# Start-up schedule: activation-table preload on the Scalar queue, and interleaving of the feature transposes with the input-projection matmuls on the Tensor queue

A Trainium2 kernel in raw Bass, reviewed for correctness before it was run.

## The reference

~~~python
import numpy as np
import jax
import jax.numpy as jnp
def _softmax(x, axis=-1):
    return jax.nn.softmax(x, axis=axis)
def _gelu(x):
    return jax.nn.gelu(x, approximate=True)
def _silu(x):
    return jax.nn.silu(x)
def _sigmoid(x):
    return jax.nn.sigmoid(x)
def _layernorm(x, axis=-1, eps=1e-05):
    m = jnp.mean(x, axis=axis, keepdims=True)
    v = jnp.var(x, axis=axis, keepdims=True)
    return (x - m) / jnp.sqrt(v + eps)
def _scatter_add(tgt, idx, src, axis=0):
    return tgt.at[idx].add(src)
def _segment_sum(src, seg, n):
    return jax.ops.segment_sum(src, seg, n)
kernel_name = 'mk_lm_tower_d1_tok_ids256_r4_ffdf00'
def setup_inputs(seed: int=0):
    np.random.seed(seed)
    _w = jnp.asarray
    def _rec_inputs():
        import jax
        import jax.numpy as jnp
        _rk = jax.random.key(seed)
        x = jax.random.randint(jax.random.fold_in(_rk, 1), (2, 2048), 0, 75, jnp.int32)
        mask_BS_i0_1 = jnp.where(jnp.ones((2, 2048), dtype=bool), 0, 1).astype(jnp.int32)
        itok_BS_0_299 = jax.random.randint(jax.random.fold_in(_rk, 22), (2, 2048), 0, 75, jnp.int32)
        return (x, mask_BS_i0_1, itok_BS_0_299)
    x, mask_BS_i0_1, itok_BS_0_299 = _rec_inputs()
    def _L0_tok_setup():
        import jax, jax.numpy as jnp
        import numpy as np
        NUM_SKILLS = 75
        EMB_SIZE = 64
        CURVE_DIM = 64
        B, S = (128, 200)
        def _running_counts(q, r):
            b, s = q.shape
            rows = jnp.arange(b)
            valid = (q >= 0) & (q < NUM_SKILLS)
            idx = jnp.clip(q, 0, NUM_SKILLS - 1)
            def step(carry, xs):
                att, cor = carry
                it, rt, vt = xs
                att = att.at[rows, it].add(vt.astype(jnp.int32))
                cor = cor.at[rows, it].add((rt * vt).astype(jnp.int32))
                return ((att, cor), (att[rows, it], cor[rows, it]))
            init = (jnp.zeros((b, NUM_SKILLS), jnp.int32), jnp.zeros((b, NUM_SKILLS), jnp.int32))
            xs = (idx.T, r.T, valid.T)
            _, (a_t, c_t) = jax.lax.scan(step, init, xs)
            return (a_t.T.astype(jnp.float32), c_t.T.astype(jnp.float32), valid)
        key = jax.random.key(seed)
        ks = jax.random.split(key, 11)
        d3 = CURVE_DIM // 3
        dm = d3 + CURVE_DIM % 3
        return {'q': jax.random.randint(ks[0], (B, S), 0, NUM_SKILLS, dtype=jnp.int32), 'r': jax.random.randint(ks[1], (B, S), 0, 2, dtype=jnp.int32), 'qry': jax.random.randint(ks[2], (B, S), 0, NUM_SKILLS, dtype=jnp.int32), 'skill_w': jax.random.normal(ks[3], (d3,), jnp.float32), 'skill_b': jax.random.normal(ks[4], (d3,), jnp.float32), 'att_w': jax.random.normal(ks[5], (d3,), jnp.float32), 'att_b': jax.random.normal(ks[6], (d3,), jnp.float32), 'mast_w': jax.random.normal(ks[7], (dm,), jnp.float32), 'mast_b': jax.random.normal(ks[8], (dm,), jnp.float32), 'proj_w': jax.random.normal(ks[9], (EMB_SIZE, CURVE_DIM), jnp.float32) * 0.05, 'proj_b': jax.random.normal(ks[10], (EMB_SIZE,), jnp.float32)}
    _L0_tok_all = _L0_tok_setup()
    _L0_tok_in = {k: v for k, v in _L0_tok_all.items() if k in ('skill_w', 'skill_b', 'att_w', 'att_b', 'mast_w', 'mast_b', 'proj_w', 'proj_b')}
    del _L0_tok_all
    def _L0_attn_setup():
        import jax, jax.numpy as jnp
        import numpy as np
        B, S, DIM = (8, 1024, 64)
        DI, K, N, R = (128, 2, 16, 16)
        key = jax.random.key(seed)
        ks = jax.random.split(key, 10)
        s = 0.02
        return {'x': jax.random.normal(ks[0], (B, S, DIM), jnp.float32), 'W_in': jax.random.normal(ks[1], (2 * DI, DIM), jnp.float32) * s, 'conv_w': jax.random.normal(ks[2], (DI, DI), jnp.float32) * s, 'conv_b': jax.random.normal(ks[3], (DI,), jnp.float32) * s, 'x_proj_w': jax.random.normal(ks[4], (K, R + 2 * N, DI), jnp.float32) * s, 'dt_w': jax.random.normal(ks[5], (K, DI, R), jnp.float32) * s, 'dt_b': jax.random.normal(ks[6], (K, DI), jnp.float32) * s, 'A_logs': jax.random.uniform(ks[7], (K * DI, N), jnp.float32), 'Ds': jnp.ones((K * DI,), jnp.float32), 'ln_w': jnp.ones((DI,), jnp.float32), 'ln_b': jnp.zeros((DI,), jnp.float32), 'W_out': jax.random.normal(ks[8], (DIM, DI), jnp.float32) * s}
    _L0_attn_all = _L0_attn_setup()
    _L0_attn_in = {k: v for k, v in _L0_attn_all.items() if k in ('W_in', 'conv_w', 'conv_b', 'x_proj_w', 'dt_w', 'dt_b', 'A_logs', 'Ds', 'ln_w', 'ln_b', 'W_out')}
    del _L0_attn_all
    def _L0_ffn_setup():
        import jax, jax.numpy as jnp
        import numpy as np
        B, T, IN_DIM = (64, 64, 64)
        HID, OUT_DIM = (128, 64)
        N_LAYERS, N_EXPERTS, N_SHARED = (2, 16, 1)
        key = jax.random.key(seed)
        ks = jax.random.split(key, 10)
        s = 0.02
        x = jax.random.normal(ks[0], (B, T, IN_DIM), dtype=jnp.float32)
        route_id = jax.random.randint(ks[1], (B,), 0, N_EXPERTS)
        Wi = jax.random.normal(ks[2], (HID, IN_DIM), dtype=jnp.float32) * s
        bi = jnp.zeros((HID,), dtype=jnp.float32)
        Wr = jax.random.normal(ks[3], (N_LAYERS, N_EXPERTS, HID, HID), dtype=jnp.float32) * s
        br = jax.random.normal(ks[4], (N_LAYERS, N_EXPERTS, HID), dtype=jnp.float32) * s
        Ws = jax.random.normal(ks[5], (N_LAYERS, N_SHARED, HID, HID), dtype=jnp.float32) * s
        bs = jax.random.normal(ks[6], (N_LAYERS, N_SHARED, HID), dtype=jnp.float32) * s
        Wo = jax.random.normal(ks[7], (OUT_DIM, HID), dtype=jnp.float32) * s
        bo = jnp.zeros((OUT_DIM,), dtype=jnp.float32)
        return {'x': x, 'route_id': route_id, 'Wi': Wi, 'bi': bi, 'Wr': Wr, 'br': br, 'Ws': Ws, 'bs': bs, 'Wo': Wo, 'bo': bo}
    _L0_ffn_all = _L0_ffn_setup()
    _L0_ffn_in = {k: v for k, v in _L0_ffn_all.items() if k in ('route_id', 'Wi', 'bi', 'Wr', 'br', 'Ws', 'bs', 'Wo', 'bo')}
    del _L0_ffn_all
    return {'x': x, 'mask_BS_i0_1': mask_BS_i0_1, 'itok_BS_0_299': itok_BS_0_299, 'L0_tok_skill_w': _L0_tok_in['skill_w'], 'L0_tok_skill_b': _L0_tok_in['skill_b'], 'L0_tok_att_w': _L0_tok_in['att_w'], 'L0_tok_att_b': _L0_tok_in['att_b'], 'L0_tok_mast_w': _L0_tok_in['mast_w'], 'L0_tok_mast_b': _L0_tok_in['mast_b'], 'L0_tok_proj_w': _L0_tok_in['proj_w'], 'L0_tok_proj_b': _L0_tok_in['proj_b'], 'L0_attn_W_in': _L0_attn_in['W_in'], 'L0_attn_conv_w': _L0_attn_in['conv_w'], 'L0_attn_conv_b': _L0_attn_in['conv_b'], 'L0_attn_x_proj_w': _L0_attn_in['x_proj_w'], 'L0_attn_dt_w': _L0_attn_in['dt_w'], 'L0_attn_dt_b': _L0_attn_in['dt_b'], 'L0_attn_A_logs': _L0_attn_in['A_logs'], 'L0_attn_Ds': _L0_attn_in['Ds'], 'L0_attn_ln_w': _L0_attn_in['ln_w'], 'L0_attn_ln_b': _L0_attn_in['ln_b'], 'L0_attn_W_out': _L0_attn_in['W_out'], 'L0_ffn_route_id': _L0_ffn_in['route_id'], 'L0_ffn_Wi': _L0_ffn_in['Wi'], 'L0_ffn_bi': _L0_ffn_in['bi'], 'L0_ffn_Wr': _L0_ffn_in['Wr'], 'L0_ffn_br': _L0_ffn_in['br'], 'L0_ffn_Ws': _L0_ffn_in['Ws'], 'L0_ffn_bs': _L0_ffn_in['bs'], 'L0_ffn_Wo': _L0_ffn_in['Wo'], 'L0_ffn_bo': _L0_ffn_in['bo']}
def reference(x, mask_BS_i0_1, itok_BS_0_299, L0_tok_skill_w, L0_tok_skill_b, L0_tok_att_w, L0_tok_att_b, L0_tok_mast_w, L0_tok_mast_b, L0_tok_proj_w, L0_tok_proj_b, L0_attn_W_in, L0_attn_conv_w, L0_attn_conv_b, L0_attn_x_proj_w, L0_attn_dt_w, L0_attn_dt_b, L0_attn_A_logs, L0_attn_Ds, L0_attn_ln_w, L0_attn_ln_b, L0_attn_W_out, L0_ffn_route_id, L0_ffn_Wi, L0_ffn_bi, L0_ffn_Wr, L0_ffn_br, L0_ffn_Ws, L0_ffn_bs, L0_ffn_Wo, L0_ffn_bo):
    import jax
    import jax.numpy as jnp
    def _L0_tok_ref(q, r, qry, skill_w, skill_b, att_w, att_b, mast_w, mast_b, proj_w, proj_b):
        import jax, jax.numpy as jnp
        import numpy as np
        NUM_SKILLS = 75
        EMB_SIZE = 64
        CURVE_DIM = 64
        B, S = (128, 200)
        def _running_counts(q, r):
            b, s = q.shape
            rows = jnp.arange(b)
            valid = (q >= 0) & (q < NUM_SKILLS)
            idx = jnp.clip(q, 0, NUM_SKILLS - 1)
            def step(carry, xs):
                att, cor = carry
                it, rt, vt = xs
                att = att.at[rows, it].add(vt.astype(jnp.int32))
                cor = cor.at[rows, it].add((rt * vt).astype(jnp.int32))
                return ((att, cor), (att[rows, it], cor[rows, it]))
            init = (jnp.zeros((b, NUM_SKILLS), jnp.int32), jnp.zeros((b, NUM_SKILLS), jnp.int32))
            xs = (idx.T, r.T, valid.T)
            _, (a_t, c_t) = jax.lax.scan(step, init, xs)
            return (a_t.T.astype(jnp.float32), c_t.T.astype(jnp.float32), valid)
        attempts, correct, valid = _running_counts(q, r)
        mastery = correct / jnp.maximum(attempts, 1.0)
        skill_f = q.astype(jnp.float32)
        s_enc = skill_f[..., None] * skill_w + skill_b
        n_enc = attempts[..., None] * att_w + att_b
        m_enc = mastery[..., None] * mast_w + mast_b
        tup = jnp.concatenate([s_enc, n_enc, m_enc], axis=-1)
        traj = jnp.einsum('bsc,ec->bse', tup, proj_w) + proj_b
        return jnp.where(valid[..., None], traj, 0.0)
    def _L0_attn_ref(x, W_in, conv_w, conv_b, x_proj_w, dt_w, dt_b, A_logs, Ds, ln_w, ln_b, W_out):
        import jax, jax.numpy as jnp
        import numpy as np
        B, S, DIM = (8, 1024, 64)
        DI, K, N, R = (128, 2, 16, 16)
        Bb, L, dim = x.shape
        K_, DI_, R_ = dt_w.shape
        N_ = A_logs.shape[-1]
        xz = x @ W_in.T
        xx, z = jnp.split(xz, 2, axis=-1)
        z = jax.nn.silu(z)
        xx = jnp.einsum('ed,bld->bel', conv_w, xx) + conv_b[None, :, None]
        xx = jax.nn.silu(xx)
        xs = jnp.stack([xx, jnp.flip(xx, axis=-1)], axis=1)
        x_dbl = jnp.einsum('bkdl,kcd->bkcl', xs, x_proj_w)
        dts, Bs, Cs = jnp.split(x_dbl, [R_, R_ + N_], axis=2)
        dts = jnp.einsum('bkrl,kdr->bkdl', dts, dt_w)
        A = -jnp.exp(A_logs.astype(jnp.float32)).reshape(K_, DI_, N_)
        Dvec = Ds.astype(jnp.float32).reshape(K_, DI_)
        delta = jax.nn.softplus(dts + dt_b[None, :, :, None])
        dT = jnp.moveaxis(delta, -1, 0)
        uT = jnp.moveaxis(xs, -1, 0)
        BsT = jnp.moveaxis(Bs, -1, 0)
        CsT = jnp.moveaxis(Cs, -1, 0)
        def step(h, inp):
            dt, ut, bt, ct = inp
            h = jnp.exp(dt[..., None] * A) * h + (dt * ut)[..., None] * bt[:, :, None, :]
            y = jnp.einsum('bkdn,bkn->bkd', h, ct)
            return (h, y)
        h0 = jnp.zeros((Bb, K_, DI_, N_), jnp.float32)
        _, ysT = jax.lax.scan(step, h0, (dT, uT, BsT, CsT))
        out_y = jnp.moveaxis(ysT, 0, -1) + Dvec[None, :, :, None] * xs
        y = out_y[:, 0] + jnp.flip(out_y[:, 1], axis=-1)
        y = jnp.swapaxes(y, 1, 2)
        mu = y.mean(-1, keepdims=True)
        var = y.var(-1, keepdims=True)
        y = (y - mu) / jnp.sqrt(var + 1e-05) * ln_w + ln_b
        y = y * z
        return y @ W_out.T
    def _L0_ffn_ref(x, route_id, Wi, bi, Wr, br, Ws, bs, Wo, bo):
        import jax, jax.numpy as jnp
        import numpy as np
        B, T, IN_DIM = (64, 64, 64)
        HID, OUT_DIM = (128, 64)
        N_LAYERS, N_EXPERTS, N_SHARED = (2, 16, 1)
        flat = x.reshape(-1, x.shape[-1])
        n_tok = flat.shape[0]
        route = jnp.repeat(route_id, n_tok // route_id.shape[0])
        h = jax.nn.relu(flat @ Wi.T + bi)
        n_layers, n_experts = (Wr.shape[0], Wr.shape[1])
        for l in range(n_layers):
            shared = (jnp.einsum('nd,shd->snh', h, Ws[l]) + bs[l][:, None, :]).mean(axis=0)
            routed = jnp.zeros_like(h)
            for e in range(n_experts):
                ye = h @ Wr[l, e].T + br[l, e]
                routed = routed + jnp.where((route == e)[:, None], ye, 0.0)
            h = jax.nn.relu(shared + routed + h)
        out = h @ Wo.T + bo
        return out.reshape(*x.shape[:-1], out.shape[-1])
    h = _L0_tok_ref(x, mask_BS_i0_1, itok_BS_0_299, L0_tok_skill_w, L0_tok_skill_b, L0_tok_att_w, L0_tok_att_b, L0_tok_mast_w, L0_tok_mast_b, L0_tok_proj_w, L0_tok_proj_b)
    h = h + _L0_attn_ref(_layernorm(h, axis=-1), L0_attn_W_in, L0_attn_conv_w, L0_attn_conv_b, L0_attn_x_proj_w, L0_attn_dt_w, L0_attn_dt_b, L0_attn_A_logs, L0_attn_Ds, L0_attn_ln_w, L0_attn_ln_b, L0_attn_W_out)
    h = h + _L0_ffn_ref(_layernorm(h, axis=-1), L0_ffn_route_id, L0_ffn_Wi, L0_ffn_bi, L0_ffn_Wr, L0_ffn_br, L0_ffn_Ws, L0_ffn_bs, L0_ffn_Wo, L0_ffn_bo)
    return h
_drawn_inputs = setup_inputs
def setup_inputs(seed=0):
    import zlib
    import numpy as np
    out = dict(_drawn_inputs(seed))
    spreads = {'L0_attn_Ds': (1.0, 0.6),
     'L0_attn_ln_w': (1.0, 0.6),
     'L0_attn_ln_b': (0.0, 0.8),
     'L0_ffn_bi': (0.0, 0.8),
     'L0_ffn_bo': (0.0, 0.8)}
    factors = {'L0_tok_skill_b': 3.161,
     'L0_tok_att_b': 3.801,
     'L0_tok_mast_b': 3.344,
     'L0_attn_W_in': 8.0,
     'L0_attn_conv_w': 8.0,
     'L0_attn_conv_b': 8.0,
     'L0_attn_x_proj_w': 8.0,
     'L0_attn_dt_w': 8.0,
     'L0_attn_dt_b': 8.0,
     'L0_attn_A_logs': 8.0,
     'L0_attn_W_out': 8.0,
     'L0_ffn_Wi': 8.0,
     'L0_ffn_Wr': 8.0,
     'L0_ffn_br': 8.0,
     'L0_ffn_Ws': 8.0,
     'L0_ffn_bs': 8.0,
     'L0_ffn_Wo': 8.0}
    for name, (base, spread) in spreads.items():
        noise = np.random.default_rng([zlib.crc32(name.encode()), seed]).standard_normal(out[name].shape)
        drawn = base * np.exp(spread * noise) if base else spread * noise
        out[name] = jnp.asarray(drawn.astype(out[name].dtype))
    for name, factor in factors.items():
        out[name] = (out[name] * factor).astype(out[name].dtype)
    return out
~~~

## The kernel before

This version passed the check below.

Parts that the change does not touch are left out, as marked.

~~~python
from contextlib import ExitStack
import concourse.bass as bass
from concourse import mybir
F32 = mybir.dt.float32
BF16 = mybir.dt.bfloat16
I32 = mybir.dt.int32
U16 = mybir.dt.uint16
ALU = mybir.AluOpType
ACT = mybir.ActivationFunctionType
AX = mybir.AxisListType
ds = bass.ds
B, L = 2, 2048
NSK = 75
E = 64
DI = 128
K = 2
N = 16
R = 16
HID = 128
NX = 16
NL = 2
NR = 64
TG = B * L // NR
T = B * L
NC = T // 128
CB = L // 128
CH = 1024
HC = 512
SL = 256
NSEG = B * K * (L // CH)
UN = 4
IT = N // UN
NF = 4
FR = 3 * 3 * NF
BR = 96
BCR = 112
EPS = 1e-5
BIG = 1e17
Q = T // HC
GQ = HC // TG
CF = {}
# ... lines 42 to 46 left out
CFW = _at
CBF = {"tri": (0, 128), "ind": (128, 128 + CB * CB), "ident": (128 + CB * CB, 256 + CB * CB)}
CBW = 256 + CB * CB
CHN = ["conv_b", "dt_b0", "dt_b1", "d0", "d1", "ln_w", "ln_b", "bi", "bo"]
# ... lines 51 to 53 left out
def bass_lm_tower(nc, tok, consts, constb, cmask, chan, tokm, projt, wint, convt, xbc, xdt, dtw, alog, wout, wit, ws, wo,
                  wr, brb, route, routeb, wsum, out):
    with ExitStack() as ctx:
        def sb(name, shape, dt=F32):
            return ctx.enter_context(nc.sbuf_tensor(name, shape, dt))
        def sem(name):
            return ctx.enter_context(nc.semaphore(name))
        ps = ctx.enter_context(nc.psum_tensor("ps", [128, 8, 512], F32))
# ... lines 62 to 111 left out
        GC = 3 * 128
# ... lines 113 to 166 left out
            "carry_saved", "p_done", "sum_done", "y_taken"))
        q_sq, q_var, q_ln, q_rs, q_t1, q_t, q_o, q_h1 = (sem(n) for n in (
            "y_squared", "y_var", "y_ln", "y_rstd", "y_scaled", "y_gated", "o_ready", "h1_ready"))
        q_sq2, q_var2, q_ln2, q_rs2, q_hn, q_w, q_f0, q_l0, q_f1, q_l1, q_f2, q_wo, q_out = (
            sem(n) for n in ("h1_squared", "h1_var", "h1_ln", "h1_rstd", "h1_normed", "wi_ready", "f0_ready",
                             "l0_ready", "f1_ready", "l1_ready", "f2_ready", "wo_ready", "out_ready"))
        we_loaded = [[sem(f"experts_loaded{p}{half}") for half in range(2)] for p in range(2)]
        out_stored = sem("out_stored")
        W2, WDT = slice(0, FR), slice(FR, FR + K * DI)
        GX, GRAM = slice(WDT.stop, WDT.stop + FR), slice(WDT.stop + FR, WDT.stop + FR + NF * NF)
        def con(name, rows=128):
            a, b_ = CF[name]
            return cf[0:rows, a:b_]
        def chn(name, rows=128):
            i = CHN.index(name)
            return ch[0:rows, i:i + 1]
        def cb_view(ap):
            return ap.rearrange("p (b c) -> p c b", b=B)
        def prepared(s, it):
            return it if s == 0 else 2 + (s - 1) * IT + it
        def slice_at(s, it):
            b, k, c = segment(s)
            return b * L + c * CH + (it * SL if k == 0 else it * -SL + (IT - 1) * SL)
        def phys(k, h):
            return h if k == 0 else 1 - h
        def cbn(name, rows=128):
            a, b_ = CBF[name]
            return cbf[0:rows, a:b_]
        def is_first(it):
            return isinstance(it, int)
        def opt_ge(eng, s, v, ok):
            if ok:
                eng.wait_ge(s, v)
        def snapped(eng, v):
            return v if isinstance(v, int) else eng.snap(v)
        def experts(eng, q, p, half):
            for i in range(GQ // 2):
                g = half * (GQ // 2) + i
                e = eng.value_load(slot[0:1, ds(q * GQ + g, 1)], min_val=0, max_val=NX)
                eng.dma_start(we[:, p * GQ + g, :, :], wsum[ds(e, 1)].rearrange("o i l j -> i (o l) j")
                              ).then_inc(we_loaded[p][half], 16)
        def prep_parts(eng, s, it, width, o, local):
            eng.wait_ge(x_mid, prepared(s, it) + 1)
            eng.tensor_tensor(pr[:, s % 2, ds(local, width)], xm[:, o:o + width], xr[:, o:o + width], ALU.add
                              ).then_inc(x_parts, 1)
        def prep_du(eng, s, it, width, local, t0):
            eng.wait_ge(x_delta, prepared(s, it) + 1)
            eng.tensor_tensor(du[:, s % 2, ds(local, width)], dl[:, s % 2, ds(local, width)], u[:, ds(t0, width)],
                              ALU.mult).then_inc(x_du, 1)
        bank_in, bank_var, bank_h1, bank_ffn = (0, 4), (2, 5), (1, 6), (3, 7)
        block = ctx.enter_context(nc.Block())
        @block.sync
        def _(sp):
            sp.dma_start(tk[:], tok).then_inc(s_tok, 16)
            sp.dma_start(cf[:, 0:NSK], consts[:, 0:NSK]).then_inc(s_iota, 16)
            sp.dma_start(cbf[:], constb.bitcast(BF16)).then_inc(s_cb, 16)
            sp.dma_start(cm[:], cmask.bitcast(BF16)).then_inc(s_cm, 16)
            sp.dma_start(cf[:, NSK:CFW], consts[:, NSK:CFW]).then_inc(s_con, 16)
            sp.dma_start(si[:], ws).then_inc(s_si, 16)
            for dst, src in ((al, alog), (wou, wout), (wi_, wit), (wo_, wo), (br, brb), (rtb, routeb), (rt, route)):
                sp.dma_start(dst[:], src).then_inc(s_late, 16)
            sp.dma_start(wall, wr.rearrange("x i l j -> i x l j")).then_inc(s_wall, 16)
            sp.wait_ge(si_ready, 1)
            sp.wait_ge(wall_summed, 1)
            sp.dma_start(wsum[0:NX].rearrange("x i l j -> i x l j"), wall).then_inc(wsum_stored, 16)
            sp.dma_start(wsum[NX], si[:]).then_inc(wsum_stored, 16)
            sp.wait_ge(route_step, 5)
            sp.wait_ge(wsum_stored, 32)
            for q in range(2):
                experts(sp, q, q, 0)
            with sp.Fori(0, Q // 2 - 1) as qq:
                for p in range(2):
                    sp.wait_ge(q_l1, 2 * qq + p + 1)
                    experts(sp, 2 * qq + p + 2, p, 0)
                for p in range(2):
                    sp.wait_ge(q_out, 2 * qq + p + 1)
                    sp.dma_start(out[:, ds((2 * qq + p) * HC, HC)], z[0:E, ds((2 * qq + p) * HC, HC)]
                                 ).then_inc(out_stored, 16)
            for q in (Q - 2, Q - 1):
                sp.wait_ge(q_out, q + 1)
                sp.dma_start(out[:, q * HC:(q + 1) * HC], z[0:E, q * HC:(q + 1) * HC]).then_inc(out_stored, 16)
            sp.wait_ge(out_stored, 16 * Q)
        @block.gpsimd
        def _(pool):
            pool.wait_ge(s_cm, 16)
            pool.tensor_copy(cmf[:], cm[:]).then_inc(cmf_ready, 1)
            pool.wait_ge(s_con, 16)
            pool.wait_ge(si_ready, 1)
            pool.wait_ge(s_wall, 16)
            pool.tensor_tensor(wall, wall, si[:].unsqueeze(1).to_broadcast([HID, NX, NL, HID]), ALU.add
                               ).then_inc(wall_summed, 1)
            pool.tensor_copy(selb[:], con("sel").unsqueeze(2).to_broadcast([128, 2 * N, 128])).then_inc(sel_ready, 1)
            pool.wait_ge(route_step, 5)
            pool.wait_ge(wsum_stored, 32)
            for q in range(2):
                experts(pool, q, q, 1)
            def product(s, it, j):
                st = s * N + it * UN + j
                pool.wait_ge(b_copied, 2 * st + 2)
                pool.tensor_tensor(bv[:, j, :], bv[:, j, :], du[:, s % 2, :], ALU.mult).then_inc(mul_done, 1)
            def turn(s, it):
                nx = s + 1
                if nx < NSEG:
                    nb, nk, nc_ = segment(nx)
                    local = snapped(pool, it * SL if nk == 0 else it * -SL + (IT - 1) * SL)
                for j in range(UN):
                    product(s, it, j)
                    if j == 1 and nx < NSEG:
                        prep_parts(pool, nx, it, SL, 0, local)
                    if j == 2 and nx < NSEG:
                        prep_du(pool, nx, it, SL, local, nb * L + nc_ * CH + local)
            for s in range(NSEG):
                pool.wait_ge(x_du, prepared(s + 1, 0))
                turn(s, 0)
                with pool.Fori(1, IT) as it:
                    turn(s, it)
            with pool.Fori(0, Q // 2 - 1) as qq:
                for p in range(2):
                    pool.wait_ge(q_l1, 2 * qq + p + 1)
                    experts(pool, 2 * qq + p + 2, p, 1)
        @block.scalar
        def _(act):
            for dst, src in ((tm, tokm), (pt, projt), (win, wint), (cvt, convt), (xb, xbc), (xd, xdt), (dw, dtw),
                             (ch, chan)):
                act.dma_start(dst[:], src).then_inc(s_w, 16)
            act.wait_ge(tot_ready, 1)
            act.activation(tot[:], ps[0:CB, 0, 0:B * NSK], ACT.Copy).then_inc(tot_sb, 1)
            act.preload_act_table_set("natural_log_exp_and_others")
            act.wait_ge(tot_ready, 2)
            act.activation(totr[:], ps[0:CB, 0, 256:256 + B * NSK], ACT.Copy).then_inc(tot_sb, 1)
            act.wait_ge(set1, 1)
            act.activation(w2[:], ps[0:E, 7, W2], ACT.Copy).then_inc(set1_sb, 1)
            act.activation(wdt[:], ps[:, 7, WDT].rearrange("p (k d) -> p k d", k=K), ACT.Copy).then_inc(set1_sb, 1)
            act.wait_ge(set2, 1)
            act.activation(gx[:], ps[:, 7, GX], ACT.Copy).then_inc(set2_sb, 1)
            act.activation(gram[:], ps[:, 7, GRAM], ACT.Copy).then_inc(gram_sb, 1)
            act.wait_ge(s_late, 16 * 7)
            act.activation(na[:], al[:], ACT.Exp).then_inc(exp_a, 1)
            act.wait_ge(exp_a, 1)
            act.activation(na[:], na[:], ACT.Copy, scale=-1.0).then_inc(neg_a, 1)
            act.wait_ge(ss_ready, 4)
            act.activation(ss[:, 2, :], ss[:, 1, :], ACT.Ln).then_inc(rstd_ready, 1)
            act.wait_ge(rstd_ready, 1)
            act.activation(ss[:, 0, :], ss[:, 2, :], ACT.Exp, scale=-0.5).then_inc(rstd_ready, 1)
            act.preload_act_table_set("silu_and_others")
            for w, (dst, bias) in enumerate(((u, chn("conv_b")), (z, 0.0))):
                if w == 1:
                    act.wait_ge(wsum_stored, 32)
                for i in range(Q):
                    act.wait_ge(xz_ready, w * Q + i + 1)
                    act.activation(dst[:, i * HC:(i + 1) * HC], ps[:, 4 + i % 4, :], ACT.Silu, bias=bias
                                   ).then_inc(xz_done, 1)
            act.preload_act_table_set("natural_log_exp_and_others")
            def prep_exp(s, it, t0, width, bank, bc, o):
                _, k, _ = segment(s)
                act.wait_ge(x_ready, prepared(s, it) + 1)
                act.activation(xe[:, o:o + width], bank[:, :], ACT.Exp, bias=chn(f"dt_b{k}")).then_inc(x_exp, 1)
                act.activation(xh[:, o:o + width], bc, ACT.Identity, scale=con("mbc", BCR)[:, 0:1]).then_inc(x_hi, 1)
            def prep_ln(s, it, width, o):
                act.wait_ge(x_min, prepared(s, it) + 1)
                act.activation(xl[:, o:o + width], xe[:, o:o + width], ACT.Ln, bias=1.0).then_inc(x_ln, 1)
                act.wait_ge(x_rest, prepared(s, it) + 1)
                act.activation(xm[:, o:o + width], xr[:, o:o + width], ACT.Identity, scale=con("mbc", BCR)[:, 1:2]
                               ).then_inc(x_mid, 1)
            for i in range(2):
                prep_exp(0, i, i * HC, HC, ps[:, 1 + 2 * i, :], ps[0:BCR, 2 * i, :], i * HC)
            for i in range(2):
                prep_ln(0, i, HC, i * HC)
            def copy_b(s, n, j, h, bank=7):
                s, n = (s + 1, n - N) if is_first(n) and n >= N else (s, n)
                g = 2 * (s * N + n) + h
                t = phys(segment(s)[1], h) * HC
                act.wait_ge(b_ready, g + 1)
                act.activation(bv[:, j, t:t + HC], ps[:, bank, :], ACT.Copy).then_inc(b_copied, 1)
            def save_carry(s, n, j):
                if s % 2 == 0:
                    e = CH - 1 if segment(s)[1] == 0 else 0
                    act.activation(carry[:, ds(n, 1)], hv[:, j % 2, e:e + 1], ACT.Copy).then_inc(carry_saved, 1)
            def state(s, n, j, ahead, after):
                _, k, _ = segment(s)
                for h in range(2):
                    g = 2 * (s * N + n) + h
                    t = phys(k, h) * HC
                    opt_ge(act, scan_done, g - 1, not (s == 0 and is_first(n) and n == 0))
                    if ahead:
                        copy_b(s, n + 2, (j + 2) % UN, h)
                    if h == 0:
                        if not is_first(n) or n >= 2:
                            save_carry(s, n - 2, j)
                        elif s > 0:
                            save_carry(s - 1, N - 2 + n, j)
                    act.activation(ps[:, 2 + h, :], dl[:, s % 2, t:t + HC], ACT.Exp,
                                   scale=na[:, ds(k * N + n, 1)]).then_inc(a_ready, 1)
                    after(h)
            def take_y(s, w):
                b, k, c = segment(s)
                t = b * L + c * CH + w * HC
                act.wait_ge(sum_done, 2 * N * (s + 1) - 1 + w)
                act.activation(ysv[:, w * HC:(w + 1) * HC] if s % 4 == 0 else u[:, t:t + HC], ps[:, w, :], ACT.Copy
                               ).then_inc(y_taken, 1)
            def turn(s, it):
                def after(j, h):
                    if j == 0 and s + 1 < NSEG:
                        if h == 0:
                            prep_exp(s + 1, it, None, SL, ps[:, 6, SL:2 * SL], ps[0:BCR, 6, 0:SL], 0)
                        else:
                            prep_ln(s + 1, it, SL, 0)
                    if is_first(it) and it == 0 and j == 2 and s > 0 and (s - 1) % 4 != 1:
                        take_y(s - 1, h)
                    if s == NSEG - 1:
                        early(it * UN + j, h)
                for j in range(UN):
                    state(s, it * UN + j, j, not (s == NSEG - 1 and is_first(it) and it == IT - 1 and j >= 2),
                          lambda h: after(j, h))
            def squares(qq):
                for p in range(2):
                    q = 2 * qq + p
                    act.activation(sq[:, p, :], u[:, q * HC:(q + 1) * HC], ACT.Square).then_inc(q_sq, 1)
            def first_relu(q):
                act.wait_ge(q_w, q + 1)
                act.activation(fa0[:, q, :], ps[:, (6, 4)[q], :], ACT.Relu, bias=chn("bi")).then_inc(q_f0, 1)
            def early(n, h):
                for q in range(2):
                    step = (n - 8 * q, h)
                    if step == (0, 1):
                        if q == 0:
                            act.wait_ge(y_taken, 6)
                        else:
                            act.wait_ge(q_var2, q)
                        act.activation(sq0, u[:, q * HC:(q + 1) * HC], ACT.Square).then_inc(q_sq, 1)
                    elif step == (2, 0):
                        opt_ge(act, q_hn, q, q > 0)
                        act.wait_ge(q_var, q + 1)
                        act.activation(rs0, ps[:, 6, :], ACT.Ln, bias=eps[:, 0:1]).then_inc(q_ln, 1)
                    elif step == (2, 1):
                        act.wait_ge(q_ln, q + 1)
                        act.activation(rs0, rs0, ACT.Exp, scale=-0.5).then_inc(q_rs, 1)
                    elif step == (6, 0):
                        act.wait_ge(q_o, q + 1)
                        act.activation(z[0:E, q * HC:(q + 1) * HC], ps[0:E, 6, :], ACT.Copy).then_inc(q_h1, 1)
                        act.activation(h0[E:128, :], ps[E:128, 6, :], ACT.Copy).then_inc(h0_saved, 1)
                    elif step == (6, 1):
                        act.wait_ge(h0_saved, q + 1)
                        act.activation(sq0[E:128, :], h0[E:128, :], ACT.Square).then_inc(q_sq2, 1)
                    elif step == (8, 0):
                        act.wait_ge(q_var2, q + 1)
                        act.activation(rs0[E:128, :], ps[E:128, 6, :], ACT.Ln, bias=eps[E:128, 0:1]).then_inc(q_ln2, 1)
                        act.wait_ge(q_ln2, q + 1)
                        act.activation(rs0[E:128, :], rs0[E:128, :], ACT.Exp, scale=-0.5).then_inc(q_rs2, 1)
                if (n, h) == (11, 0):
                    first_relu(0)
            act.wait_ge(neg_a, 1)
            for g in range(4):
# ... lines 420 to 483 left out
        def _(dve):
# ... lines 485 to 581 left out
            in_parts(0, 5)
            for c0 in range(4):
                dve.wait_ge(fts_ready, c0 + 1)
                dve.tensor_copy(f36[:, 1, c0 * 1024:(c0 + 1) * 1024], ps[0:FR, c0, :].bitcast(BF16)
                                ).then_inc(fts_copied, 1)
            dve.wait_ge(s_late, 16 * 7)
# ... lines 588 to 616 left out
            dve.tensor_scalar(slot[:], rtw[:, 3, :], float(NX), None, ALU.add).then_inc(route_step, 1)
            for c0 in range(4):
                dve.wait_ge(fts_ready, 4 + c0 + 1)
                dve.tensor_copy(f36[:, 0, c0 * 1024:(c0 + 1) * 1024], ps[0:FR, c0, :].bitcast(BF16)
                                ).then_inc(fts_copied, 1)
            def prep_a(s, it, width, bc, o):
# ... lines 623 to 693 left out
                if n == 8:
                    first_normed(0)
            def turn(s, it):
                nx = s + 1
                if nx < NSEG:
                    nk = segment(nx)[1]
                    local = snapped(dve, it * SL if nk == 0 else it * -SL + (IT - 1) * SL)
                for j in range(UN):
                    def middle():
                        if j == 0 and nx < NSEG:
                            prep_a(nx, it, SL, ps[0:BCR, 6, 0:SL], 0)
                    state(s, it * UN + j, j, middle)
                    if s == NSEG - 1:
                        early(it * UN + j)
                    if j == 0 and nx < NSEG:
                        prep_b(nx, it, SL, ps[:, 6, SL:2 * SL], 0, dl[:, nx % 2, ds(local, SL)])
            for s in range(NSEG):
                turn(s, 0)
                if s < NSEG - 1:
                    with dve.Fori(1, IT) as it:
                        turn(s, it)
                else:
                    for it in range(1, IT):
                        turn(s, it)
            product(NSEG - 1, N - 1, UN - 1, 1, False)
            def gated(qq):
                for p in range(2):
                    q = 2 * qq + p
                    dve.wait_ge(q_rs, q + 1)
                    dve.scalar_tensor_tensor(tt[:, p, :], u[:, ds(q * HC, HC)], chn("ln_w"), rs[:, p, :],
                                             ALU.mult, ALU.mult).then_inc(q_t1, 1)
                for p in range(2):
                    q = 2 * qq + p
                    dve.wait_ge(q_t1, q + 1)
                    dve.scalar_tensor_tensor(tt[:, p, :], tt[:, p, :], chn("ln_b"), z[:, ds(q * HC, HC)],
                                             ALU.add, ALU.mult).then_inc(q_t, 1)
            def normed(qq):
                for p in range(2):
                    dve.wait_ge(q_rs2, 2 * qq + p + 1)
                    dve.tensor_tensor(hn[E:128, p, :], ps[E:128, bank_h1[p], :], rs[E:128, p, :], ALU.mult
                                      ).then_inc(q_hn, 1)
            def result(qq):
                for p in range(2):
                    q = 2 * qq + p
                    h = z[0:E, ds(q * HC, HC)]
                    dve.wait_ge(q_wo, q + 1)
                    dve.scalar_tensor_tensor(h, ps[0:E, bank_ffn[p], :], chn("bo", E), h, ALU.add, ALU.add
                                             ).then_inc(q_out, 1)
            first_normed(1)
            with dve.Fori(0, Q // 2 - 1) as qq:
                gated(qq + 1)
                normed(qq + 1)
                result(qq)
            result(Q // 2 - 1)
        @block.tensor
        def _(pe):
            def totals(data, ones, col):
                for i in range(CB):
                    m = pe.matmul(ps[0:CB, 0, col:col + B * NSK], ones[:, i * CB:(i + 1) * CB],
                                  data[:, i].rearrange("p b s -> p (b s)"), start=(i == 0), stop=(i == CB - 1))
                m.then_inc(tot_ready, 1)
            def counts(w, g):
                t_in, m_in, data, before = ((cbn("tri"), cm, oh, tot), (con("tri"), cmf, ohq, totr))[w]
                if w == 1:
                    pe.wait_ge(cum_used, g + 1)
                for i in range(3 * g, min(3 * g + 3, CB)):
                    dst = ps[:, 1 + g, (i % 3) * B * NSK:(i % 3 + 1) * B * NSK]
                    pe.matmul(dst, t_in, data[:, i].rearrange("p b s -> p (b s)"), start=True, stop=False)
                    m = pe.matmul(dst, m_in[:, i * 128:(i + 1) * 128], before[:], start=False, stop=True)
                m.then_inc(cum_ready, 1)
            pe.wait_ge(s_cb, 16)
            pe.wait_ge(onehot, 1)
            totals(oh, cbn("ind"), 0)
            pe.wait_ge(s_cm, 16)
            pe.wait_ge(tot_sb, 1)
            for g in range(6):
                counts(0, g)
            pe.wait_ge(s_con, 16)
            pe.wait_ge(onehot_r, 1)
            totals(ohq, con("indf"), 256)
            pe.wait_ge(s_w, 16 * 8)
            pe.wait_ge(proj_c, 3)
            pe.matmul(ps[0:E, 7, W2], pt[:, E:2 * E], tm[:], start=True, stop=True)
            for k in range(K):
                at = WDT.start + k * DI
                m = pe.matmul(ps[:, 7, at:at + DI], xd[:, k, :], dw[:, k, :], start=True, stop=True)
            m.then_inc(set1, 1)
            pe.wait_ge(tot_sb, 2)
            pe.wait_ge(cmf_ready, 1)
            counts(1, 0)
            counts(1, 1)
            pe.wait_ge(set1_sb, 2)
            pe.wait_ge(pair_ready, 1)
            pe.matmul(ps[:, 7, GX], win[:, 0:DI], w2[:], start=True, stop=True)
            pe.matmul(ps[:, 7, GRAM], con("one64", E), wpair[:].rearrange("p f g -> p (f g)"),
                      start=True, stop=True).then_inc(set2, 1)
            counts(1, 2)
            counts(1, 3)
            pe.wait_ge(set2_sb, 1)
            pe.matmul(ps[0:FR, 0, 0:128], tm[:], pt[:], start=True, stop=True)
            pe.matmul(ps[0:FR, 0, 128:128 + DI], gx[:], cvt[:], start=True, stop=True)
            pe.matmul(ps[0:FR, 0, 128 + DI:128 + 2 * DI], w2[:], win[:, DI:2 * DI], start=True, stop=True
                      ).then_inc(set3, 1)
            counts(1, 4)
            counts(1, 5)
            def parts_t(v, c0):
                for i in range(8):
                    m = pe.transpose(ps[0:FR, c0, :].bitcast(BF16)[:, i * 128:(i + 1) * 128],
                                     parts[:, v, 8 * c0 + i].rearrange("p i j f -> p (i j f)"), cbn("ident"))
                m.then_inc(fts_ready, 1)
            pe.wait_ge(part_step, 5)
            pe.wait_ge(g_step, 4)
            pe.wait_ge(cum_used, 12)
            pe.wait_ge(gram_sb, 1)
            parts_t(1, 0)
            for w in range(2):
                wt = g36[:, 128 + w * DI:128 + (w + 1) * DI]
                for i in range(Q):
                    if w == 0 and i % 2 == 0:
                        if i < 6:
                            parts_t(1, i // 2 + 1)
                        pe.wait_ge(fts_copied, i // 2 + 1)
                    opt_ge(pe, xz_done, w * Q + i - 3, w * Q + i > 3)
                    pe.matmul(ps[:, 4 + i % 4, :], wt, f36[:, 1, i * HC:(i + 1) * HC], start=True, stop=True
                              ).then_inc(xz_ready, 1)
                    if w * Q + i in (6, 7, 8, 9):
                        c0 = w * Q + i - 6
                        pe.wait_ge(part_step, 9)
                        pe.wait_ge(fts_copied, c0 + 1)
                        parts_t(0, c0)
            def prep(s, u_ap, bc, dt):
                k = segment(s)[1]
                pe.matmul(bc, xb[:, k, :], u_ap, start=True, stop=True)
                pe.matmul(dt, wdt[:, k, :], u_ap, start=True, stop=True).then_inc(x_ready, 1)
            for i in range(2):
                pe.wait_ge(fts_copied, 6 + 2 * i)
                prep(0, u[:, i * HC:(i + 1) * HC], ps[0:BCR, 2 * i, :], ps[:, 1 + 2 * i, :])
            def spread(s, n, h, bank, which, ready):
                s, n = (s + 1, n - N) if is_first(n) and n >= N else (s, n)
                k = segment(s)[1]
                t = phys(k, h) * HC
                pe.matmul(ps[:, bank, :], selb[0:BCR, ds(which * N + n, 1), :].rearrange("p o d -> p (o d)"),
                          pr[:, s % 2, t:t + HC], start=True, stop=True).then_inc(ready, 1)
            def spread_c(s, n, h):
                g = 2 * (s * N + n) + h
                opt_ge(pe, p_done, g - 1, not (s == 0 and is_first(n) and n == 0))
                spread(s, n, h, 4 + h, 1, c_ready)
            def add_up(s, n, j, w, stop=False):
                st = s * N + n
                if w == 0:
                    pe.wait_ge(p_done, 2 * st + 2)
                pe.matmul(ps[:, w, :], con("cen128"), pv[:, j, w * HC:(w + 1) * HC], start=False, stop=stop
                          ).then_inc(sum_done, 1)
            def begin_y(s, w):
                b, k, c = segment(s)
                t = b * L + c * CH + w * HC
                opt_ge(pe, y_taken, 2 * ((0, 1, 0, 2)[s % 4] + 3 * (s // 4)) - 1 + w, s > 0)
                if k == 0:
                    pe.matmul(ps[:, w, :], dcen[:], u[:, t:t + HC], start=True, stop=False)
                else:
                    pe.matmul(ps[:, w, :], con("ident"), ysv[:, w * HC:(w + 1) * HC], start=True, stop=False)
            def var(qq):
                for p in range(2):
                    pe.wait_ge(q_sq, 2 * qq + p + 1)
                    pe.matmul(ps[:, bank_var[p], :], con("one128"), sq[:, p, :], start=True, stop=True
                              ).then_inc(q_var, 1)
            def attention_out(qq):
                for p in range(2):
                    q = 2 * qq + p
                    pe.wait_ge(q_t, q + 1)
                    pe.matmul(ps[:, bank_h1[p], :], wou[:], tt[:, p, :], start=True, stop=False)
                    pe.matmul(ps[:, bank_h1[p], :], g36[:, 0:128], f36[:, 0, ds(q * HC, HC)], start=False, stop=True
                              ).then_inc(q_o, 1)
            def var2(qq):
                for p in range(2):
                    pe.wait_ge(q_sq2, 2 * qq + p + 1)
                    pe.matmul(ps[:, bank_var[p], :], con("one64")[E:128, :], sq[E:128, p, :], start=True, stop=True
                              ).then_inc(q_var2, 1)
            def ffn_in(qq):
                for p in range(2):
                    pe.wait_ge(q_hn, 2 * qq + p + 1)
                    pe.matmul(ps[:, bank_in[p], :], wi_[E:128, :], hn[E:128, p, :], start=True, stop=True).then_inc(q_w, 1)
            def first_ffn_in(q):
                pe.wait_ge(q_hn, q + 1)
                pe.matmul(ps[:, (6, 4)[q], :], wi_[E:128, :], hn0[E:128, :], start=True, stop=True).then_inc(q_w, 1)
            def early(n):
                for q in range(2):
                    step = n - 8 * q
                    if step == 1:
                        pe.wait_ge(q_sq, q + 1)
                        pe.matmul(ps[:, 6, :], con("one128"), sq0, start=True, stop=True).then_inc(q_var, 1)
                    elif step == 5:
                        pe.wait_ge(q_t, q + 1)
                        pe.wait_ge(wou_step, 3)
                        pe.matmul(ps[:, 6, :], wou[:], tt0, start=True, stop=False)
                        pe.matmul(ps[:, 6, :], g36[:, 0:128], f36[:, 0, q * HC:(q + 1) * HC], start=False, stop=True
                                  ).then_inc(q_o, 1)
                    elif step == 7:
                        pe.wait_ge(q_sq2, q + 1)
                        pe.matmul(ps[:, 6, :], con("one64")[E:128, :], sq0[E:128, :], start=True, stop=True
                                  ).then_inc(q_var2, 1)
                if n == 10:
                    pe.wait_ge(q_ln, 2)
                    first_ffn_in(0)
            def layer(l, qq, p):
                q = 2 * qq + p
                src, ready, done = ((fa, q_f0, q_l0), (fb, q_f1, q_l1))[l]
                if is_first(qq) and qq == 0 and l == 0:
                    src = fa0
                bank = bank_ffn[p]
                if l == 0:
                    if not isinstance(qq, int) or qq > 0:
                        pe.wait_ge(q_out, q - 1)
                    for half in range(2):
                        pe.wait_ge(we_loaded[p][half], 16 * (GQ // 2) * (qq + 1))
                pe.wait_ge(ready, q + 1)
                pe.matmul(ps[:, bank, :].rearrange("p (g t) -> p g t", t=TG), brp[:, l * HID:(l + 1) * HID],
                          ohr[:, ds(q * GQ, GQ)].unsqueeze(2).to_broadcast([BR, GQ, TG]), start=True, stop=False)
                for g in range(GQ):
                    m = pe.matmul(ps[:, bank, g * TG:(g + 1) * TG], we[:, p * GQ + g, l, :],
                                  src[:, p, g * TG:(g + 1) * TG], start=False, stop=(g == GQ - 1))
                m.then_inc(done, 1)
            def ffn_out(qq):
                for p in range(2):
                    pe.wait_ge(q_f2, 2 * qq + p + 1)
                    pe.matmul(ps[:, bank_ffn[p], :], wo_[:], fc[:, p, :], start=True, stop=True).then_inc(q_wo, 1)
            def both(qq):
                layer(0, qq, 0)
                layer(0, qq, 1)
                layer(1, qq, 0)
                attention_out(qq + 1)
                layer(1, qq, 1)
                var2(qq + 1)
                ffn_out(qq)
                if qq + 2 < Q // 2:
                    pe.wait_ge(q_ln2, 2 * qq + 4)
                    var(qq + 2)
                ffn_in(qq + 1)
            def turn(s, it):
                nx = s + 1
                for j in range(UN):
                    n = it * UN + j
                    if j == 0 and nx < NSEG:
                        nb, nk, nc_ = segment(nx)
                        local = snapped(pe, it * SL if nk == 0 else it * -SL + (IT - 1) * SL)
                        pe.wait_ge(x_delta, prepared(nx, it))
                        if is_first(it) and it == 0 and s == 0:
                            pe.wait_ge(b_copied, 4)
                        prep(nx, u[:, ds(nb * L + nc_ * CH + local, SL)], ps[0:BCR, 6, 0:SL], ps[:, 6, SL:2 * SL])
                    for h in range(2):
                        g = 2 * (s * N + n) + h
                        if not is_first(it) or it > 0:
# ... lines 946 to 1000 left out
def constants():
# ... lines 1002 to 1012 left out
    put("iota", np.tile(np.arange(NSK, dtype=np.float32), (128, 1)))
# ... lines 1014 to 1022 left out
    put("indf", np.tile(np.eye(CB, dtype=np.float32).reshape(1, -1), (128, 1)))
# ... lines 1024 to 1033 left out
def kernel(**inputs):
# ... lines 1035 to 1059 left out
    arrays = {
# ... lines 1061 to 1064 left out
        "tokm": np.tile(m, (1, FR // NF)),
# ... lines 1066 to 1070 left out
        "wr": f["Wr"].transpose(1, 3, 0, 2), "brb": np.tile(np.pad(bb, ((0, 31 - NX), (0, 0))), (3, 1)), "route": route, "routeb": np.tile(route, (BR, 1)),
# ... lines 1072 to 1074 left out
    args = [nc.dram_tensor(n, v.shape, mybir.dt.from_np(v.dtype), kind="ExternalInput").ap()
            for n, v in arrays.items()]
    args.append(nc.dram_tensor("wsum", (NX + 1, HID, NL, HID), F32, kind="Internal").ap())
    args.append(nc.dram_tensor("h_t", (E, T), F32, kind="ExternalOutput").ap())
# ... lines 1079 to 1082 left out
~~~

## The change

The change takes two waits out of the start-up phase. The load of the exp/ln table set moves ahead of the first wait on the Scalar queue, so it runs while the queue would be idle. On the Tensor queue the four transposes of part set 0 are spread between projection matmuls 3, 5, 7 and 9 instead of running together after 6 to 9, so the Vector engine gets its second round of copies earlier and the Tensor queue stays evenly filled.

~~~diff
--- before.py
+++ after.py
@@ -288,11 +288,11 @@
         def _(act):
             for dst, src in ((tm, tokm), (pt, projt), (win, wint), (cvt, convt), (xb, xbc), (xd, xdt), (dw, dtw),
                              (ch, chan)):
                 act.dma_start(dst[:], src).then_inc(s_w, 16)
+            act.preload_act_table_set("natural_log_exp_and_others")
             act.wait_ge(tot_ready, 1)
             act.activation(tot[:], ps[0:CB, 0, 0:B * NSK], ACT.Copy).then_inc(tot_sb, 1)
-            act.preload_act_table_set("natural_log_exp_and_others")
             act.wait_ge(tot_ready, 2)
             act.activation(totr[:], ps[0:CB, 0, 256:256 + B * NSK], ACT.Copy).then_inc(tot_sb, 1)
             act.wait_ge(set1, 1)
             act.activation(w2[:], ps[0:E, 7, W2], ACT.Copy).then_inc(set1_sb, 1)
@@ -815,10 +815,10 @@
                         pe.wait_ge(fts_copied, i // 2 + 1)
                     opt_ge(pe, xz_done, w * Q + i - 3, w * Q + i > 3)
                     pe.matmul(ps[:, 4 + i % 4, :], wt, f36[:, 1, i * HC:(i + 1) * HC], start=True, stop=True
                               ).then_inc(xz_ready, 1)
-                    if w * Q + i in (6, 7, 8, 9):
-                        c0 = w * Q + i - 6
+                    if w * Q + i in (3, 5, 7, 9):
+                        c0 = (w * Q + i - 3) // 2
                         pe.wait_ge(part_step, 9)
                         pe.wait_ge(fts_copied, c0 + 1)
                         parts_t(0, c0)
             def prep(s, u_ap, bc, dt):
~~~

## The check

The check is the build for the chip, then a run in the instruction-level simulator with its race detector on. The run must end, and the outputs must be finite and agree with the reference within bounds. The ways it can end:

A. it passes
B. a data race: two accesses to the same memory (SBUF, PSUM or DRAM) that nothing orders, a PSUM bank conflict among them
C. a semaphore race: a wait that different increments can meet, or an increment or clear that is not ordered with a wait and can change what the wait sees
D. deadlock or hang: instructions wait on each other for ever, whether the build finds the cycle, the simulator stops, or the run times out
E. NaN or inf turns up in an output or on the way
F. wrong values: finite, but they differ from the reference by more than the check allows
G. a read of memory that was never written or still holds another tile's data, or an access out of bounds
H. the build refuses the kernel: no space, an operand or instruction that the hardware rules do not allow, or a check of the builder such as low-precision accumulation
I. the chip stops the program with an error

## The review, before the run

**Table preload.** `preload_act_table_set("natural_log_exp_and_others")` now precedes `act.wait_ge(tot_ready, 1)`. The activations up to `Exp` on `na` are all `Copy`, and the Trainium skill (ScalarE: Activation LUTs) says such cheap functions sit in every set. No buffer or semaphore is touched. The later `silu_and_others` preload is unchanged. Safe.

**Order of the transposes.** `Q = 4096/512 = 8`, so all `i` from 0 to 7 with `w == 0` come first. Set 1 is issued as `parts_t(1, 0)` before the loop, then `parts_t(1, i // 2 + 1)` at i = 0, 2 and 4. Each `parts_t` adds one to `fts_ready`.

Old order of the increments:
- 1 to 4: set 1, banks 0 to 3 (the last at i = 4).
- 5 to 8: set 0, banks 0 to 3 (i = 6, 7, 8, 9).

New order, with `(3, 5, 7, 9)`:
- 1: set 1 bank 0.
- 2: set 1 bank 1 (i = 0).
- 3: set 1 bank 2 (i = 2).
- 4: **set 0 bank 0** (end of i = 3).
- 5: **set 1 bank 3** (start of i = 4).
- 6, 7, 8: set 0 banks 1, 2, 3 (i = 5, 7, 9).

**The consumer still counts in the old order.** The Vector engine runs `dve.wait_ge(fts_ready, c0 + 1)` and copies `ps[0:FR, c0, :]` into `f36[:, 1, ...]`. For c0 = 3 it waits for 4, which the transpose into bank 0 now supplies. The copy of bank 3 is released before `parts_t(1, 3)` has completed.

**Does anything else order the two?** Before `parts_t(1, 3)` the Tensor queue has waited on `fts_copied` only for `>= 1` (at i = 0), `>= 2` (at i = 2) and `>= 1` (inside i = 3). The wait for 3 at i = 4 stands after the transpose, and so does the `xz_done` wait. The bank 3 copy is the fourth `fts_copied` increment, so it is not ordered before the transpose either. The write and the read of bank 3, partitions 0 to 35, are therefore unordered. They also become ready almost together, because the eight transposes into bank 3 directly follow the increment that releases the copy. The Trainium skill (PSUM — Partial Sum Buffer) calls a simultaneous TensorE write and VectorE read of one bank and quadrant a collision.

**What the copy could read.** `counts(w, 2)` left fp32 counts in columns 0 to 449 of bank 3. No shown line before the transpose writes columns 450 to 511. A copy that wins outright could pick up NaN. Matmuls i = 6 and 7 would then use wrong features for tokens 3072 to 4095.

**Remaining counts.** In the second round, c0 = 0 waits for 5, and bank 0 was finished at 4. c0 = 1, 2, 3 wait for 6, 7, 8, which are the matching transposes. Only the first-round copy of bank 3 is misaligned.

**Reuse of banks by set 0.** `parts_t(0, c0)` waits `fts_copied >= c0 + 1`, so each bank's set 1 copy is done before the overwrite. Safe for c0 = 0, 1, 2.

**Deadlock.** `part_step >= 9` at i = 3 is fed by `in_parts(0, 5)`, which stands before the first copy in the Vector program. No circular wait appears. `fts_copied` still reaches 8, so `wait_ge(fts_copied, 6 + 2 * i)` in the prologue holds.

**Semaphore ownership.** Only the Tensor queue increments `fts_ready`, in program order. The value 4 always comes from the same instruction. It is the wrong instruction, but the semaphore itself is not raced.

**Build rules, shapes, dtypes.** The same instructions with the same operands are emitted. `c0 = (w * Q + i - 3) // 2` gives 0, 1, 2, 3. Safe.

Least trusted place: the tuple `(3, 5, 7, 9)`, whose first entry precedes `parts_t(1, 3)` at i = 4 while both share `fts_ready`.

Chances: A 2, B 79, C 4, D 1, E 7, F 3, G 3, H 0, I 1.

Forecast: B

## The result

The version read memory that it had not written, or went out of bounds.

~~~text
RuntimeError: Attempt to read data for psum tensor ps (id: 1) accessed memory that's partially uninitialized
~~~

## The repair

A later version passed the same check. Against the failing version:

~~~diff
--- before.py
+++ after.py
@@ -795,29 +795,28 @@
             pe.matmul(ps[0:FR, 0, 128 + DI:128 + 2 * DI], w2[:], win[:, DI:2 * DI], start=True, stop=True
                       ).then_inc(set3, 1)
             counts(1, 4)
             counts(1, 5)
             def parts_t(v, c0):
                 for i in range(8):
                     m = pe.transpose(ps[0:FR, c0, :].bitcast(BF16)[:, i * 128:(i + 1) * 128],
                                      parts[:, v, 8 * c0 + i].rearrange("p i j f -> p (i j f)"), cbn("ident"))
                 m.then_inc(fts_ready, 1)
-            pe.wait_ge(part_step, 5)
+            pe.wait_ge(part_step, 9)
             pe.wait_ge(g_step, 4)
             pe.wait_ge(cum_used, 12)
             pe.wait_ge(gram_sb, 1)
-            parts_t(1, 0)
+            for c0 in range(4):
+                parts_t(1, c0)
             for w in range(2):
                 wt = g36[:, 128 + w * DI:128 + (w + 1) * DI]
                 for i in range(Q):
                     if w == 0 and i % 2 == 0:
-                        if i < 6:
-                            parts_t(1, i // 2 + 1)
                         pe.wait_ge(fts_copied, i // 2 + 1)
                     opt_ge(pe, xz_done, w * Q + i - 3, w * Q + i > 3)
                     pe.matmul(ps[:, 4 + i % 4, :], wt, f36[:, 1, i * HC:(i + 1) * HC], start=True, stop=True
                               ).then_inc(xz_ready, 1)
                     if w * Q + i in (3, 5, 7, 9):
                         c0 = (w * Q + i - 3) // 2
                         pe.wait_ge(part_step, 9)
                         pe.wait_ge(fts_copied, c0 + 1)
                         parts_t(0, c0)
~~~

## Which parts matter

Each of these was run through the same check:

- only the part of the repair at lines 804 to 804 (from `pe.wait_ge(part_step, 5)`) of the failing version: read memory that it had not written, or went out of bounds, as before
- only the part of the repair at lines 808 to 808 (from `parts_t(1, 0)`) of the failing version: failed with a data race ("PsumBankConflict: PSUM bank conflict (core 0): DVE READ(ps) and the earlier PE WRITE(ps) both use PSUM bank 1, partitions 0-31, and nothing orders them: the earlier instruction is PE instruction #140 and engine DVE is only synchronized with PE instructions through #120. Two engines may not access one 2048-byte PSUM bank within the same 32-partition quadrant at the same time, reads included and whether or not their bytes overlap (here partitions 0-35 on PE and 0-35 on DVE): the bank is one single-ported RAM per partition and the hardware does not arbitrat")
- only the part of the repair at lines 813 to 814 (from `if i < 6:`) of the failing version: deadlocked ("DeadlockException: Deadlock detected! / simulate(): machine quiescent with 27 timeline(s) still parked — deadlock: /   core 0 I-1323: parked on SemWait { wait: SyncWait { sync_type: semaphore, id: 146, ant_name: Some("xz_ready"), wait_mode: sem_ge_imm, wait_value: Some(3), wait_reg: None }, receive_overhead_ns: 8 }")
- the repair without its part at lines 804 to 804 (from `pe.wait_ge(part_step, 5)`) of the failing version: passed the check
- the repair without its part at lines 808 to 808 (from `parts_t(1, 0)`) of the failing version: deadlocked ("DeadlockException: Deadlock detected! / simulate(): machine quiescent with 27 timeline(s) still parked — deadlock: /   core 0 I-1323: parked on SemWait { wait: SyncWait { sync_type: semaphore, id: 146, ant_name: Some("xz_ready"), wait_mode: sem_ge_imm, wait_value: Some(3), wait_reg: None }, receive_overhead_ns: 8 }")
- the repair without its part at lines 813 to 814 (from `if i < 6:`) of the failing version: failed with a data race ("PsumBankConflict: PSUM bank conflict (core 0): DVE READ(ps) and the earlier PE WRITE(ps) both use PSUM bank 1, partitions 0-31, and nothing orders them: the earlier instruction is PE instruction #140 and engine DVE is only synchronized with PE instructions through #120. Two engines may not access one 2048-byte PSUM bank within the same 32-partition quadrant at the same time, reads included and whether or not their bytes overlap (here partitions 0-35 on PE and 0-35 on DVE): the bank is one single-ported RAM per partition and the hardware does not arbitrat")

## Why

**The fault.** `fts_ready` counts finished groups of eight transposes but does not say which group finished. The Vector engine's first loop runs `dve.wait_ge(fts_ready, c0 + 1)` and then copies `ps[0:FR, c0, :]`. It therefore relies on increments 1 to 4 coming from set 1, banks 0 to 3, in that order.

With `(3, 5, 7, 9)` the Tensor queue issues them as follows:
- Increment 1: `parts_t(1, 0)`, before the loop.
- Increment 2: `parts_t(1, 1)` at i = 0.
- Increment 3: `parts_t(1, 2)` at i = 2.
- Increment 4: `parts_t(0, 0)` at the end of i = 3, into bank 0.
- Increment 5: `parts_t(1, 3)` at the start of i = 4, into bank 3.

The copy with c0 = 3 is released at 4, one transpose group too early. No later wait holds it back.

**How the message arises.** Among the lines shown, the only earlier writer of bank 3 is `counts(w, 2)`, which fills 3 × 150 = 450 of the 512 fp32 columns. The copy reads all 512 (1024 as BF16). Columns 450 to 511 lie wholly in the slice of the eighth transpose of `parts_t(1, 3)`: BF16 columns 896 to 1023, which are fp32 columns 448 to 511. A copy that runs before that eighth transpose reads part written and part unwritten memory, hence "partially uninitialized". The message names `ps` but no bank, and some lines that might touch `ps` are left out. Bank 3 is thus an inference, though the counts fit it.

**The repair.** Two parts work together. The loop `for c0 in range(4): parts_t(1, c0)` issues all of set 1 before the matmuls. Removing `if i < 6: parts_t(1, i // 2 + 1)` drops the old copies of those calls. Increments 1 to 4 are again set 1, and 5 to 8 are set 0. This cures the fault, because each copy's wait once more names its own transpose. Moving set 1 forward is safe for the banks, since `pe.wait_ge(cum_used, 12)` already stands before it.

The runs of parts bear this out:
- The early loop without the removal transposes set 1 into bank 1 a second time at i = 0, ahead of any `fts_copied` wait. That fits the reported conflict on bank 1, partitions 0 to 35.
- The removal without the early loop deadlocks. In code order, the Tensor queue reaches `pe.wait_ge(fts_copied, i // 2 + 1)` at i = 2, which wants 2, before the next transpose, at the end of i = 3. The Vector engine's second copy wants `fts_ready` at 2, and only that later transpose would supply it. Two matmuls have been issued by then, which matches the Scalar wait for `xz_ready` at 3.
- Raising `part_step` from 5 to 9 is not needed. Alone it fails as before, and the repair without it passed.

The moved table preload has nothing to do with the fault: the passing versions keep it.

Going back to `(6, 7, 8, 9)` while keeping the preload move should also restore the order (not run). The evidence does not settle how many of the eight transposes had finished when the copy read the bank.

## On a chip

It can do harm: the copy and the transposes into bank 3 are unordered. By the Trainium skill (PSUM — Partial Sum Buffer), an overlap raises a collision error and mostly spoils the read, while a copy that ran wholly first would take whatever the bank held, so the features of tokens 3072 to 4095 would be wrong. The refusal of unwritten bytes itself is the simulator's; no chip run is shown.

## The review in hindsight

The review found the cause: the shifted increment 4, the early copy of bank 3, and even the unwritten columns 450 to 511. It chose B where the result was G, to which it gave only 3.

The statement "They also become ready almost together" was right, but it does not settle which report comes first, and 79 on B went beyond it. The review then wrote that "A copy that wins outright could pick up NaN" and did not follow that branch through. If the read goes first, the unwritten columns stop the run at the read, before the later write can be paired with it as a conflict.

The order of the transposes inside `parts_t` would have raised the weight of that branch. Of the eight transposes of `parts_t(1, 3)`, only the last writes columns 450 to 511, so a copy that ran ahead of all eight would meet unwritten bytes. The relative timing could not be fixed by reading, so B remained a fair second choice.

## What to carry to other kernels

When a producer's calls are reordered and share one counting semaphore, list every increment with the buffer it stands for, and set each consumer's wait value against that list. A total that still adds up proves nothing about which buffer is ready.

When a wait comes loose, check what the bytes held before. If any were never written, a read that goes first can be reported as an uninitialised read rather than as a race. When calls are moved earlier to restore the order, remove the old calls as well: here the duplicates caused a bank conflict.
